# A change to a kernel

A Trainium2 kernel in raw Bass. Each change is traced through the code before it is run; then its result is given, and at the end why.

## The inputs

From the reference program:

~~~python
kernel_name = 'mk_gnn_resnorm_d4_gnn_r8_0a070f'
~~~

The reference program's inputs, by name, type and shape:

~~~text
x: float32 [1024, 512]
src: int32 [16384]
dst: int32 [16384]
L0_gnn_W: float32 [512, 512]
L0_gnn_b: float32 [512]
L0_gnn_diffusion_weights: float32 [4]
L1_gnn_W: float32 [512, 512]
L1_gnn_b: float32 [512]
L2_gnn_wc: float32 [512, 512]
L2_gnn_wn: float32 [512, 512]
L2_gnn_bias: float32 [512]
L3_gnn_Ws: float32 [8, 512, 64]
L3_gnn_Wb: float32 [8, 64]
L3_gnn_a_w: float32 [8, 128]
L3_gnn_a_b: float32 [8]
~~~

## The kernel

This version passes the check below. Parts that the changes do not touch are left out, as marked.

~~~python
from contextlib import ExitStack
import concourse.bass as bass
from concourse import mybir
# ... lines 4 to 9 stand in the diff
P = 128
N = 1024
D = 512
E = 16384
NT = N // P
KT = D // P
HALF = 512
H = 8
DH = D // H
STEPS = 3
EPS = 1e-5
SLOPE = 0.2
GROUP = 256
NG = E // GROUP
NC = GROUP // P
# ... lines 25 to 30 left out
WSCALE = 64.0
ASCALE = 1.0 / 32
EXACT = 2048.0
YW = 2 * (DH + 1)
OS = 9
VMAX, WXMAX = 3.5, 120.0
QMAX, QMIN = 8e6, 1e-30
LN16 = 2.772588722239781
CA = 2
HT = NT // 2 - 1
# ... lines 41 to 46 stand in the diff
    with ExitStack() as ctx:
        def sb(name, shape, dt):
            return ctx.enter_context(nc.sbuf_tensor(name, shape, dt))
        def sem(name):
            return ctx.enter_context(nc.semaphore(name))
        ps = ctx.enter_context(nc.psum_tensor("ps", [P, NT, HALF], F32))
        c32 = sb("c32", [P, NT, N], F32)
        cst = sb("cst", [P, NT, N], F16)
        cts = sb("cts", [P, NT, N], F16)
        adj = sb("adj", [P, NT, N], F16)
        xcur = sb("xcur", [P, NT, D], F32)
        acc = sb("acc", [P, NT, D], F32)
        ub = acc[:].rearrange("p a b -> p (a b)").rearrange("p (q v n) -> p q v n", q=2, v=2)
        xTs = sb("xTs", [P, 2, KT, N], F16)
        xT32 = xTs[:].rearrange("p v k n -> p (v k n)").bitcast(F32).rearrange("p (k n) -> p k n", k=KT)
        big = sb("big", [P, 4 * 2 * KT * D + 4 * NT * D], F16)
# ... lines 63 to 71 left out
        wx = cts[:].rearrange("p a b -> p (a b)").bitcast(F32).rearrange("p (a b) -> p a b", a=NT)
        SLOT = {"W0": 0, "W1": 1, "wc": 2, "wn": 3, "W3": 0}
        c_left = adj
# ... lines 75 to 91 stand in the diff
        ones16 = sb("ones16", [P, P], F16)
        ones_b = sb("ones_b", [1, P], F16)
        sel = sb("sel", [H, H + 1, P], F16)
        epsc = sb("epsc", [P, 1], F32)
# ... lines 96 to 108 left out
        row_i = sb("row_i", [NG, 2], I32)
        width = sb("width", [NG, 1], F32)
        top = sb("top", [NG, 1], F32)
# ... lines 112 to 120 stand in the diff
        f_flag = sb("f_flag", [1, 2], F32)
        iota_n = cflat[:, 0:N]
        oh_far = cflat[:, N:2 * N]
# ... lines 124 to 134 left out
        nan = sb("nan", [P, NT], F32)
        st = sb("st", [P, 2, 6], F32)
        mv = sb("mv", [P, 2, 2], F32)
        std = sb("std", [P, NT], F32)
        rstd = sb("rstd", [P, NT], F32)
        nmr = sb("nmr", [P, NT], F32)
        abT = sb("abT", [P, KT, VCOL + H], F32)
        wa = sb("wa", [P, 2, KT, VCOL + H], F16)
        wbc = sb("wbc", [P, KT], F32)
# ... lines 144 to 166 stand in the diff
        T, EX, PR = (tep[:, 2 * i:2 * i + 2, :] for i in range(3))
        oT = tep[0:DH + 1, 6, :]
        att = tep[:, 7, 0:HALF].rearrange("p (t d) -> p t d", d=DH)
# ... lines 170 to 173 left out
        S = Semaphores()
        def settle(pool):
            pool.wait_ge(S["const_ready"], 13)
# ... lines 177 to 192 left out
        def _(sp):
# ... lines 194 to 197 left out
            sp.dma_start(xT32, xT.rearrange("(k p) n -> p k n", p=P)).then_inc(S["xT_in"], 16)
            sp.dma_start(w0raw, W0.rearrange("(k p) n -> p k n", p=P)).then_inc(S["w_in0"], 16)
            sp.dma_start(b0f, b0.rearrange("(a d) -> a d", a=1)).then_inc(S["early_in"], 16)
            sp.dma_start(dwb[:], dw.rearrange("(a d) -> a d", a=1).broadcast_to([P, STEPS + 1])).then_inc(S["early_in"], 16)
            sp.dma_start(xcur[:], x.rearrange("(t p) d -> p t d", p=P)).then_inc(S["x_in"], 16)
# ... lines 203 to 208 stand in the diff
            flat = abT[:].rearrange("p k c -> p (k c)")
            for q in range(2):
                for u in range(2):
                    c0 = VCOL * u + q
                    sp.dma_start(flat[q * DH:(q + 1) * DH, c0:c0 + 3 * step + 1:step],
                                 aw.rearrange("(j q) (u p) -> q u p j", q=2, p=DH)[q, u],
                                 allow_slow_non_contiguous=True).then_inc(S["small_in"], 16)
            sp.wait_ge(S["h_done"], NT)
            for n, w in enumerate((W1T, wc, wn, W3, W3T)):
# ... lines 218 to 228 stand in the diff
            pool.iota(first_i[:, 1, :].rearrange("p (q two) -> p q two", two=2), [[-1, NQ], [0, 2]],
                      base=N - WIN0, channel_multiplier=0).then_inc(S["cols"], 1)
            pool.memset(zero[:], 0.0).then_inc(S["cols"], 1)
            pool.memset(id32[:], 0.0).then_inc(S["const_ready"], 1)
# ... lines 233 to 267 left out
            for layer in range(3):
                with pool.Fori(0, NT) as t:
                    pool.wait_ge(S["x_ready"], t + (layer * NT + 1))
                    settle(pool)
                    pool.tensor_tensor(cur[:, 1, 1, t, :], xcur[:, t, :], cur[:, 1, 0, t, :],
                                       ALU.subtract).then_inc(S["x_lo"], 1)
# ... lines 274 to 283 stand in the diff
                    pool.wait_ge(S["y_hi"], t + 1)
                    settle(pool)
                    pool.tensor_tensor(yh[:, t, 1], yf[:, i].rearrange("p h e d -> p h (e d)"), yh[:, t, 0],
                                       ALU.subtract).then_inc(S["y_lo"], 1)
# ... lines 288 to 294 stand in the diff
                    for q in range(2):
# ... lines 296 to 317 stand in the diff
                return act.activation(o, i, ACT.Copy, scale=scale, **kw)
            act.wait_ge(S["cols"], 3)
            for half in range(2):
                part = c32[:, half * (NT // 2):(half + 1) * (NT // 2), :].rearrange("p a n -> p (a n)")
                copy(part, zero[:].broadcast_to([P, NT // 2 * N])).then_inc(S["c32z"], 1)
# ... lines 323 to 337 left out
            def distances(i):
                if i >= 2:
                    act.wait_ge(S["lo_act"], i - 1)
                for c in range(QC):
                    act.activation(square[:, i % 2, c, :], iota_lo[:], ACT.Square,
                                   bias=chunks(nslo[:], mine[i])[:, c:c + 1]).then_inc(S["lo_square"], 1)
            def lo_hots(i):
# ... lines 345 to 348 left out
                act.activation(hot_lo[:, q % RING, :], square[:, i % 2].rearrange("p c n -> p (c n)"), ACT.Relu,
                               scale=-1.0, bias=1.0).then_inc(S["lo_act"], 1)
# ... lines 351 to 391 left out
            def z_hi(layer, t, i):
                if layer == 2:
                    act.wait_ge(S["uvc_done"], t + 1)
                    act.wait_ge(S["y_lo"], t + 1)
# ... lines 396 to 401 stand in the diff
                    act.wait_ge(S["z_done"], t + (layer * NT + 1))
                    copy(cur[:, 0, 0, t, :], ps[:, 4 + i, :], 1 / WSCALE).then_inc(S["z_hi"], 1)
            act.activation(std[:, 0:1], epsc[:], ACT.Sqrt).then_inc(S["warm"], 1)
            act.wait_ge(S["warm"], 1)
            for layer in range(3):
# ... lines 407 to 431 left out
                z_hi(layer, NT - 2, 0)
# ... lines 433 to 455 stand in the diff
                    act.wait_ge(S["u_done"], h + 1)
                    copy(ub[:, q], ps[:, 0:4, :].rearrange("p (v a) n -> p v (a n)", v=2)).then_inc(S["ub_ready"], 1)
                def exps(h, q, j):
# ... lines 459 to 461 left out
                    act.activation(EX[:, j % 2, :], T[:, j % 2, :], ACT.Exp,
                                   bias=vc[:, 1, bass.ds(j * H + h, 1)]).then_inc(S["e_ready"], 1)
# ... lines 464 to 468 left out
                with act.Fori(0, H // 2) as hp:
                    for q in range(2):
                        h = hp * 2 + q
                        for j in range(NT):
                            exps(h, q, j)
# ... lines 474 to 492 stand in the diff
            def three(bank, lhs, rhs, start=True, stop=True):
                for k in range(KT):
# ... lines 495 to 497 left out
            def part(bank, lhs, rhs, k, n, start=True, stop=True):
# ... lines 499 to 517 left out
            def h_part(t, k):
# ... lines 519 to 521 left out
                bank = ps[:, h_bank(t), :]
# ... lines 523 to 601 left out
            def attention_vectors():
                pe.wait_ge(S["w_in5"], 16)
                pe.wait_ge(S["small_in"], SMALL)
                for k in range(KT):
                    for j in range(KT):
                        mm(ps[:, 7, k * 64:k * 64 + VCOL + H], stage[:, 0, j, k * P:(k + 1) * P], abT[:, j, :],
                           start=j == 0, stop=j == KT - 1)
                for v in range(2):
# ... lines 610 to 615 stand in the diff
            for k in range(1, STEPS + 1):
# ... lines 617 to 635 left out
                if k == 1:
# ... lines 637 to 643 stand in the diff
                free(NT - 1)
                step(NT - 1, False)
            def per_tile(layer, products, before_last=None):
                pe.wait_ge(S["y_ready"], layer * NT + 6)
                products(0, 0)
                with pe.Fori(0, NT // 2 - 2) as r:
                    for i in (1, 0):
                        t = r * 2 + (2 - i)
                        transposes(layer, t + 1, 1 - i)
                        products(t, i)
                transposes(layer, NT - 2, 0)
                pe.wait_ge(S["xT_in2"], layer * NT + NT - 2)
                transposes(layer, NT - 1, 1)
                products(NT - 3, 1)
                if before_last is not None:
                    before_last()
                products(NT - 2, 0)
# ... lines 661 to 709 left out
            def products3(t, i):
                product(2, "W3", 4 + i, "wx_done", "wx_in", t + 1, t)
# ... lines 712 to 722 stand in the diff
                for half in range(2):
                    ins = three(ps[0:VCOL + H, 6 + half, :], lambda k: [wa[:, v, k, :] for v in range(2)],
# ... lines 725 to 748 stand in the diff
                ins.then_inc(S["w_done"], 1)
                with pe.Fori(0, H) as h:
# ... lines 751 to 779 left out
                with pe.Fori(0, H // 2) as hp:
                    for q in range(2):
# ... lines 782 to 791 left out
                                u_spread(h + 1)
# ... lines 793 to 827 stand in the diff
            dve.sem_inc(S["p_ready"], 2)
            dve.sem_inc(S["back_free"], 1)
            dve.sem_inc(S["z_lo"], 2)
            dve.sem_inc(S["alpha_in"], 2)
            dve.sem_inc(S["wx_in"], 2)
            dve.sem_inc(S["left_t"], 1)
# ... lines 834 to 843 stand in the diff
                links[0] += 1
                ins.then_inc(S["link"], 1)
                dve.wait_ge(S["link"], links[0])
# ... lines 847 to 1024 left out
            ts(flags[:, 1:2], f_flag[:, 1:2], EXACT, None, ALU.is_gt).then_inc(S["big_in"], 1)
            link(ts(abT[:], ps[:, 7, 0:256].rearrange("p (k c) -> p k c", c=64)[:, :, 0:VCOL + H], WSCALE, None, ALU.mult))
# ... lines 1027 to 1032 stand in the diff
                for i in range(2):
                    products_in1(r * 2 + i, i)
# ... lines 1035 to 1052 left out
            def total2(t):
                dve.wait_ge(S["gather2_done"], t + 1)
                stt(xcur[:, t, :], ps[:, t, :], gsc[:, bass.ds(t, 1)], xcur[:, t, :],
                    ALU.mult, ALU.add).then_inc(S["y_ready"], 1)
            norm_loop(2, total2)
            def wx_evict(t, i):
# ... lines 1059 to 1125 stand in the diff
                    ins.then_inc(S["glink"], 1)
                    dve.wait_ge(S["glink"], glinks[0])
# ... lines 1128 to 1174 left out
                def head_out(h):
# ... lines 1176 to 1184 left out
                    xs = xcur[:, :, bass.ds(h * DH, DH)]
# ... lines 1186 to 1195 left out
                            weights(h, j)
                        head_out(h)
# ... lines 1198 to 1259 stand in the diff
    from concourse.bass_utils import run_bass_kernel_spmd
# ... lines 1261 to 1278 left out
~~~

## The check

Each version is built for the chip and then run in the instruction-level simulator with its race detector on. The run must end, and the outputs must be finite and agree with the reference within bounds. A version can fail by a data race, a semaphore race, a deadlock, NaN or inf, wrong values, a read of memory that it has not written, or a refusal by the build. The simulator fills memory that was never written with NaN and refuses most reads of bytes that still belong to an earlier tile.

## Change 1, to the kernel above

~~~diff
--- before.py
+++ after.py
@@ -4,6 +4,7 @@
 from concourse.alu_op_type import AluOpType as ALU
 F32 = mybir.dt.float32
 F16 = mybir.dt.float16
+BF16 = mybir.dt.bfloat16
 I32 = mybir.dt.int32
 ACT = mybir.ActivationFunctionType
 AX = mybir.AxisListType.X
@@ -41,6 +42,13 @@
 VCOL = 32
 BSCALE = 64.0
 BASE_IN, LO_IN, HI_IN, REL_IN, F_LO_IN, NEG_IN, PLACE_IN, BAD_IN, F_KEY_IN = range(3, 12)
+BIG = 2.0 ** 40
+HALVES = H // 4
+CZ, AHEAD = 4, 4
+DENSE_BANK = (6, 7, 0, 1, 2, 3, 4, 5, 6, 7, 0, 1, 6, 7, 0, 1)
+DENSE_BEFORE = {8: 0, 9: 1, 10: 2, 11: 3, 12: 8, 13: 9, 14: 10, 15: 11}
+EARLY = 4
+LAST_BANKS = ((0, 3), (3, 6), (6, NT))
 def window(q):
     return q + WIN0
 def build(nc, x, xT, src, dst, W0, b0, dw, W1T, b1, wc, wn, b2, W3, W3T, b3, b3T, aw, ab, out):
@@ -75,17 +83,18 @@
         ct_left = acc[:].rearrange("p a b -> p (a b)").bitcast(F16).rearrange("p (a n) -> p a n", a=NT)
         y0 = 2 * KT * D
         yh = big[:, y0:y0 + NT * 2 * H * YW].rearrange("p (t v h n) -> p t v h n", t=NT, v=2, h=H)
-        yq = [b.rearrange("p (t v n) -> p t v n", t=NT, v=2) for b in
-              (big[:, 0:NT * 2 * YW], big[:, y0 + NT * 2 * H * YW:y0 + NT * 2 * (H + 1) * YW])]
         yf = acc[:].rearrange("p a b -> p (a b)")[:, 0:2 * H * YW].rearrange(
             "p (q h e d) -> p q h e d", q=2, h=H, e=2)
-        cz = (adj, ct_left)
-        xflat = xTs[:].rearrange("p v k n -> p (v k n)").bitcast(F32)
-        uf = xflat[:, 0:2 * N].rearrange("p (q n) -> p q n", q=2)
-        uf0 = acc[:].rearrange("p a b -> p (a b)")[:, 2 * H * YW:2 * H * YW + N]
+        xT16 = xTs[:].rearrange("p v k n -> p (v k n)").rearrange("p (a n) -> p a n", a=NT)
+        cz = (adj, ct_left, xT16, cts)
+        uf = big[:, 0:2 * KT * D].bitcast(F32).rearrange("p (q n) -> p q n", q=2)
         OW = OS * (DH + 1)
-        comb = xflat[:, 2 * N:2 * N + 2 * OW].rearrange("p (q t d) -> p q t d", q=2, t=OS)
-        attf = xflat[:, 2 * N + 2 * OW:2 * N + 2 * OW + D].rearrange("p (t d) -> p t d", d=DH)
+        cfree = c32[:].rearrange("p a n -> p (a n)")
+        dense_end = NT * H * (DH + 1)
+        dense = cfree[:, 0:dense_end].rearrange("p (t h d) -> p t h d", t=NT, h=H)
+        above = cfree[:, dense_end:dense_end + AHEAD * N // 2].bitcast(BF16).rearrange("p (b n) -> p b n", b=AHEAD)
+        comb = cfree[:, dense_end + AHEAD * N // 2:dense_end + AHEAD * N // 2 + 2 * OW].rearrange(
+            "p (q t d) -> p q t d", q=2, t=OS)
         iota_lo = sb("iota_lo", [P, P], F16)
         id32 = sb("id32", [P, P], F32)
         id16 = sb("id16", [P, P], F16)
@@ -112,9 +121,10 @@
         base = sb("base", [NG, 1], F32)
         first_i = sb("first_i", [1, 3, NG], I32)
         zero = sb("zero", [P, 1], F32)
-        nslo = sb("nslo", [P, NG, NC], F32)
-        key16 = sb("key16", [P, NG, NC], F16)
-        lo16 = sb("lo16", [P, NG, NC], F16)
+        early = sb("early", [P, 2 * NG * NC], F32)
+        nslo = early[:, 0:NG * NC].rearrange("p (g c) -> p g c", c=NC)
+        key16 = early[:, NG * NC:3 * NG * NC // 2].bitcast(F16).rearrange("p (g c) -> p g c", c=NC)
+        lo16 = early[:, 3 * NG * NC // 2:2 * NG * NC].bitcast(F16).rearrange("p (g c) -> p g c", c=NC)
         far = spare[:, 3 * D:3 * D + NC * NG].rearrange("p (g c) -> p g c", c=NC)
         far_at = sb("far_at", [P, 2], F32)
         flags = sb("flags", [1, 4], I32)
@@ -144,23 +154,27 @@
         abc = sb("abc", [H, 1], F32)
         crow = sb("crow", [H, 3], F32)
         vc = sb("vc", [P, 2, NT * H], F32)
+        uT = vc[0:H * NT].rearrange("p a n -> p (a n)")
         wxh = xTs[:].rearrange("p v k n -> p (v k n)").bitcast(F32)[:, 0:2 * NT * (DH + 1)].rearrange(
             "p (q t d) -> p q t d", q=2, t=NT)
         rden = sb("rden", [P, 2, 4], F32)
-        nv = sb("nv", [P, NT, H], F32)
+        vb = sb("vb", [P, NT, H], F32)
+        uc = sb("uc", [P, H, NT], F32)
+        abb = sb("abb", [P, H], F32)
+        crowb = sb("crowb", [P, H], F32)
+        u_rows = nc.dram_tensor("u_rows", (H, N), F32).ap()
         qc = sb("qc", [P, H, OS], F32)
         rdf = sb("rdf", [P, 2, OS], F32)
         ln16 = sb("ln16", [P, 1], F32)
-        st8 = sb("st8", [P, NT, 12], F32)
+        st8 = early[:, 0:18 * NT].rearrange("p (t s) -> p t s", t=NT)
         mv8 = sb("mv8", [P, NT, 2], F32)
-        mcol = sb("mcol", [P, NT, H], F32)
+        mcol = uc[:].rearrange("p h t -> p (h t)").rearrange("p (t h) -> p t h", t=NT)
         wm = sb("wm", [P, NT], F32)
         lim = sb("lim", [P, 4], F32)
         rows = tep[0:H]
         zrow, mrow, _, _, z0, vrow, qrow = (rows[:, i, :] for i in range(7))
         urow = rows[:, 2:4, :]
         wrow = qrow
-        usf = rows[:, 7, :].bitcast(F16).rearrange("p (v n) -> p v n", v=2)
         seen, most = tep[:, 2, :], tep[:, 3, :]
         us = adj[0:H].rearrange("p a b -> p (a b)")[:, 0:4 * N].rearrange(
             "p (v a n) -> p v a n", v=2, a=2)
@@ -203,6 +217,7 @@
             for i, b in enumerate((b1, b2, b3)):
                 sp.dma_start(bb[:, i, :], b.rearrange("(a d) -> a d", a=1).broadcast_to([P, D])).then_inc(S["small_in"], 16)
             sp.dma_start(wbc[:], b3T).then_inc(S["small_in"], 16)
+            sp.dma_start(abb[:], ab.rearrange("(a h) -> a h", a=1).broadcast_to([P, H])).then_inc(S["small_in"], 16)
             sp.dma_start(abc[:], ab.rearrange("(h a) -> h a", a=1)).then_inc(S["small_in"], 16)
             sp.wait_ge(S["const_ready"], 10)
             step = VCOL + H + 2
@@ -218,11 +233,17 @@
                 if n >= 2:
                     sp.wait_ge(S["w_lo"], n - 1)
                 sp.dma_start(stage[:, n % 2], w.rearrange("(k p) n -> p k n", p=P)).then_inc(S[f"w_in{n + 1}"], 16)
+            sp.wait_ge(S["uT_in"], 1)
+            sp.dma_start(u_rows.rearrange("h (t p) -> (h t) p", p=P), uT).then_inc(S["u_kept"], 16)
+            sp.wait_ge(S["u_kept"], 16)
+            sp.wait_ge(S["wx_done"], NT)
+            for h in range(2):
+                sp.dma_start(uf[:, h], u_rows[h:h + 1].broadcast_to([P, N])).then_inc(S[f"uf_in{h}"], 16)
             for t in range(NT):
                 sp.wait_ge(S["out_odd" if t % 2 else "out_even"], t // 2 + 1)
                 sp.dma_start(out.rearrange("(t p) d -> t p d", p=P)[t], xcur[:, t, :]).then_inc(S["out_done"], 16)
             sp.wait_ge(S["out_done"], 16 * NT)
-        SMALL = 16 * 9
+        SMALL = 16 * 10
         @block.gpsimd
         def _(pool):
             pool.iota(row_i[:, 0:1], [[0, 1]], base=0, channel_multiplier=1).then_inc(S["cols"], 1)
@@ -274,10 +295,6 @@
                     if layer < 2:
                         pool.tensor_tensor(xcur[:, t, :], xcur[:, t, :], bb[:, layer, :],
                                            ALU.add).then_inc(S["xb_ready"], 1)
-                if layer == 1:
-                    pool.wait_ge(S["gather1_done"], NT)
-                    for t in range(NT):
-                        pool.tensor_scalar(cst[:, t, :], cst[:, t, :], -1.0, None, ALU.mult).then_inc(S["neg_ready"], 1)
             with pool.Fori(0, NT // 2) as r:
                 for i in range(2):
                     t = r * 2 + i
@@ -288,7 +305,7 @@
             pool.wait_ge(S["mode"], 1)
             with pool.If(flag(pool, 2)):
                 pool.wait_ge(S["wx_in"], NT + 2)
-                pool.wait_ge(S["uf_ready"], 2)
+                pool.wait_ge(S["uv_done"], 1)
                 pool.memset(wxh[:, :, :, DH:DH + 1], 1.0).then_inc(S["ones_wxh"], 1)
                 pool.wait_ge(S["ones_wxh"], 1)
                 with pool.Fori(0, H // 2) as hp:
@@ -296,22 +313,6 @@
                         h = hp * 2 + q
                         pool.wait_ge(S["back_done"], h + 1)
                         pool.tensor_copy(wxh[:, q, :, 0:DH], wx[:, :, bass.ds(h * DH, DH)]).then_inc(S["wxh_ready"], 1)
-            with pool.Else():
-                def attend(h, q):
-                    pool.wait_ge(S["att_in"], h + 2)
-                    pool.wait_ge(S["den_ready"], h * 2 + 2)
-                    settle(pool)
-                    pool.tensor_tensor(attf, comb[:, q, 0:NT, 0:DH],
-                                       rdf[:, q, 0:NT].unsqueeze(2).broadcast_to([P, NT, DH]),
-                                       ALU.mult).then_inc(S["att_ready"], 1)
-                    pool.wait_ge(S["att_ready"], h + 1)
-                    settle(pool)
-                    xs = xcur[:, :, bass.ds(h * DH, DH)]
-                    pool.tensor_tensor(xs, xs, attf, ALU.add).then_inc(S["att_in"], 1)
-                with pool.Fori(0, H // 2 - 1) as hp:
-                    for q in range(2):
-                        attend(hp * 2 + q, q)
-                attend(H - 2, 0)
         @block.scalar
         def _(act):
             def copy(o, i, scale=1.0, **kw):
@@ -396,6 +397,9 @@
                     for e, f in enumerate((1.0, SLOPE)):
                         act.activation(yf[:, i, :, e, DH], ps[:, 2 + i, VCOL:VCOL + H], ACT.Exp, scale=f / WSCALE,
                                        bias=ln16[:]).then_inc(S["exp_in"], 1)
+                    if isinstance(t, int) and t == NT - 1:
+                        act.wait_ge(S["uc_in"], NT)
+                        act.activation(qc[:, :, 0:NT], uc[:], ACT.Exp, scale=1 - SLOPE).then_inc(S["q_in"], 1)
                     act.wait_ge(S["y_ready3"], t + 1)
                     copy(yh[:, t, 0], yf[:, i].rearrange("p h e d -> p h (e d)")).then_inc(S["y_hi"], 1)
                 else:
@@ -433,23 +437,10 @@
                 if layer < 2:
                     z_hi(layer, NT - 1, 1)
             act.sem_inc(S["e_ready"], 2)
-            act.wait_ge(S["uv_in"], 1)
-            act.activation(qrow, z0, ACT.Exp, scale=1 - SLOPE).then_inc(S["q_row"], 1)
-            def uf_evict(h, q):
-                act.wait_ge(S["uf_done"], h + 1)
-                act.wait_ge(S["cz_ready"], h * NT + NT)
-                copy(uf[:, q], ps[:, 0:2, :].rearrange("p a n -> p (a n)")).then_inc(S["uf_ready"], 1)
-            def y_head(h, q):
-                act.wait_ge(S["head_done"], h + 1)
-                copy(yq[q], yh[:, :, :, bass.ds(h, 1), :].rearrange("p t v h n -> p t v (h n)")).then_inc(S["yq_ready"], 1)
-            act.wait_ge(S["uf_done"], 1)
-            copy(uf0, ps[:, 0:2, :].rearrange("p a n -> p (a n)")).then_inc(S["uf_ready"], 1)
             z_hi(2, NT - 1, 1)
-            act.wait_ge(S["wx_done"], NT)
-            uf_evict(1, 1)
+            act.wait_ge(S["uT_done"], 1)
+            copy(uT, ps[0:H * NT, 2, 0:P]).then_inc(S["uT_in"], 1)
             act.wait_ge(S["y_lo"], NT + 2)
-            y_head(0, 0)
-            y_head(1, 1)
             act.wait_ge(S["mode"], 1)
             with act.If(flag(act, 2)):
                 def u_copy(h, q):
@@ -474,19 +465,42 @@
                             if j == 3:
                                 u_copy(h + 1, 1 - q)
                         o_evict(h)
+                act.activation(std[:, 0:1], epsc[:], ACT.Sqrt).then_inc(S["warm"], 1)
+                act.wait_ge(S["warm"], 3)
+                act.wait_ge(S["mv8_in"], NT)
+                act.activation(std[:], mv8[:, :, 1], ACT.Sqrt, bias=epsc[:]).then_inc(S["std8"], 1)
+                act.wait_ge(S["scale8"], 1)
+                for t in range(0, NT, 2):
+                    act.activation(xcur[:, t, :], xcur[:, t, :], ACT.Identity, bias=nmr[:, t:t + 1], scale=rstd[:, t:t + 1]).then_inc(S["out_even"], 1)
             with act.Else():
-                with act.Fori(0, H // 2 - 1) as hp:
-                    for q in range(2):
-                        h = hp * 2 + q
-                        uf_evict(h + 2, q)
-                        y_head(h + 2, q)
-            act.activation(std[:, 0:1], epsc[:], ACT.Sqrt).then_inc(S["warm"], 1)
-            act.wait_ge(S["warm"], 3)
-            act.wait_ge(S["mv8_in"], NT)
-            act.activation(std[:], mv8[:, :, 1], ACT.Sqrt, bias=epsc[:]).then_inc(S["std8"], 1)
-            act.wait_ge(S["scale8"], 1)
-            for t in range(0, NT, 2):
-                act.activation(xcur[:, t, :], xcur[:, t, :], ACT.Identity, bias=nmr[:, t:t + 1], scale=rstd[:, t:t + 1]).then_inc(S["out_even"], 1)
+                act.activation(std[:, 0:1], epsc[:], ACT.Sqrt).then_inc(S["warm"], 1)
+                def dense_evict(i):
+                    act.wait_ge(S["dense_done"], i + 1)
+                    copy(dense[:, i // 2, i % 2 * 4:i % 2 * 4 + 4, :].rearrange("p h d -> p (h d)"),
+                         ps[:, DENSE_BANK[i], 0:4 * (DH + 1)]).then_inc(S["dense_act"], 1)
+                evicted = 0
+                for h in range(H):
+                    act.wait_ge(S[f"uf_in{h % 2}"], 16 * (h // 2 + 1))
+                    for j in range(NT):
+                        n = h * NT + j
+                        if n >= AHEAD:
+                            act.wait_ge(S["cz_ready"], n - AHEAD + 1)
+                        act.activation(above[:, n % AHEAD, :], uf[:, h % 2], ACT.Relu, scale=BIG,
+                                       bias=vb[:, j, h:h + 1]).then_inc(S["above_in"], 1)
+                        if n % 3 == 2 and evicted < 2 * NT:
+                            dense_evict(evicted)
+                            evicted += 2
+                    if h + 2 < H:
+                        act.wait_ge(S["above_in"], (h + 1) * NT)
+                        act.dma_start(uf[:, h % 2], u_rows[h + 2:h + 3].broadcast_to([P, N])).then_inc(S[f"uf_in{h % 2}"], 16)
+                act.wait_ge(S["warm"], 3)
+                for b, (t0, t1) in enumerate(LAST_BANKS):
+                    act.wait_ge(S["mv8_in"], t1)
+                    act.activation(std[:, t0:t1], mv8[:, t0:t1, 1], ACT.Sqrt, bias=epsc[:]).then_inc(S["std8"], 1)
+                    act.wait_ge(S["scale8"], b + 1)
+                    for t in range(t0 + t0 % 2, t1, 2):
+                        act.activation(xcur[:, t, :], xcur[:, t, :], ACT.Identity, bias=nmr[:, t:t + 1],
+                                       scale=rstd[:, t:t + 1]).then_inc(S["out_even"], 1)
         @block.tensor
         def _(pe):
             mm = pe.matmul
@@ -610,6 +624,10 @@
                     for j in range(KT):
                         ins = mm(ps[0:H, 7, 256:257], abT[:, j, VCOL * v:VCOL * v + H], wbc[:, j:j + 1],
                                  start=v == 0 and j == 0, stop=v == 1 and j == KT - 1)
+                for v in range(2):
+                    for j in range(KT):
+                        ins = mm(ps[:, 7, 264:264 + H], wbc[:, j:j + 1].broadcast_to([P, P]), abT[:, j, VCOL * v:VCOL * v + H],
+                                 start=v == 0 and j == 0, stop=v == 1 and j == KT - 1)
                 pe.transpose(ps[0:1, 7, 320:320 + P], far_at[:, 1:2], id32[:]).then_inc(S["wa_done"], 1)
             pe.wait_ge(S["h_lo"], NT)
             pe.wait_ge(S["h_hi"], NT)
@@ -637,7 +655,7 @@
                     pe.wait_ge(S["inv_r"], 1)
                 elif k == STEPS:
                     pe.wait_ge(S["wa_lo"], 1)
-                    pe.wait_ge(S["crow_r"], 1)
+                    pe.wait_ge(S["crow_r"], 2)
                     pe.wait_ge(S["big_in"], 1)
                     transposes(0, 0, 0)
                     transposes(0, 1, 1)
@@ -712,11 +730,6 @@
                 pe.wait_ge(S["nv_in"], t + 1)
                 pe.wait_ge(S["exp_in"], t * 2 + 2)
                 three(ps[:, 2 + i, 0:VCOL + H], cols(xTs, t), lambda k: [wa[:, v, k, :] for v in range(2)]).then_inc(S["uvc_done"], 1)
-            def uf_spread(h):
-                for a in range(2):
-                    for v in range(2):
-                        ins = mm(ps[:, a, :], sel[:, h, :], usf[:, v, a * HALF:(a + 1) * HALF], start=v == 0, stop=v == 1)
-                ins.then_inc(S["uf_done"], 1)
             def scores_rows():
                 pe.wait_ge(S["xT_in2"], 3 * NT)
                 pe.wait_ge(S["y_ready"], 3 * NT)
@@ -725,24 +738,37 @@
                                 lambda k: [xTs[:, v, k, half * HALF:(half + 1) * HALF] for v in range(2)])
                 ins.then_inc(S["uv_done"], 1)
             pe.wait_ge(S["wa_lo"], 1)
-            per_tile(2, products3, scores_rows)
-            pe.wait_ge(S["usf_in"], 2)
-            uf_spread(0)
+            def dense_part(i, j):
+                t, half = i // HALVES, i % HALVES
+                for v in range(2):
+                    ins = mm(ps[:, DENSE_BANK[i], 0:4 * (DH + 1)], cst[:, j, t * P:(t + 1) * P],
+                             yh[:, j, v, 4 * half:4 * half + 4, DH + 1:YW],
+                             start=j == 0 and v == 0, stop=j == NT - 1 and v == 1)
+                if j == NT - 1:
+                    ins.then_inc(S["dense_done"], 1)
+            def pad(bank):
+                mm(ps[:, bank, 2 * YW:3 * YW], sel[:, H, :], sel[:, 0:2, 0:DH + 1], start=True, stop=True)
+            per_tile(2, products3)
             products3(NT - 1, 1)
-            pe.wait_ge(S["uf_ready"], 1)
-            uf_spread(1)
-            pe.wait_ge(S["q_row"], 1)
-            pe.wait_ge(S["nv_in"], NT - 1 + 2)
-            pe.wait_ge(S["exp_in"], 2 * (NT - 1) + 2)
-            for t in range(NT):
-                ins = pe.transpose(ps[:, 2, t * H:(t + 1) * H], qrow[:, t * P:(t + 1) * P], id32[0:H, 0:H])
-            ins.then_inc(S["q_done"], 1)
+            pad(7)
+            for j in range(NT - 1):
+                pe.wait_ge(S["y_hi"], j + 1)
+                pe.wait_ge(S["y_lo"], j + 3)
+                for i in range(EARLY):
+                    dense_part(i, j)
+            pe.wait_ge(S["uc_in"], NT)
+            pe.wait_ge(S["nv_in"], NT + 2)
+            pe.transpose(ps[0:H * NT, 2, 0:P], uc[:].rearrange("p h t -> p (h t)"), id32[:]).then_inc(S["uT_done"], 1)
             pe.wait_ge(S["lim_in"], 1)
             pe.transpose(ps[0:1, 3, P:2 * P], lim[:, 0:1], id32[:]).then_inc(S["lim_done"], 1)
+            pe.wait_ge(S["y_hi"], NT)
+            pe.wait_ge(S["y_lo"], NT + 2)
+            for i in range(EARLY):
+                dense_part(i, NT - 1)
             pe.wait_ge(S["mode"], 1)
             with pe.If(flag(pe, 2)):
+                scores_rows()
                 pe.wait_ge(S["wx_in"], NT + 2)
-                pe.wait_ge(S["uf_ready"], 2)
                 pe.wait_ge(S["w_row"], 1)
                 for j in range(NT):
                     ins = pe.transpose(ps[:, 0, j * H:(j + 1) * H], wrow[:, j * P:(j + 1) * P], id32[0:H, 0:H])
@@ -793,35 +819,34 @@
                         back(h)
             with pe.Else():
                 pe.wait_ge(S["wx_in"], NT + 2)
-                pe.wait_ge(S["uv_in"], 1)
-                for b in (4, 7):
-                    mm(ps[:, b, 2 * YW:3 * YW], sel[:, H, :], usf[:, 0, 0:YW], start=True, stop=True)
-                pe.wait_ge(S["y_lo"], NT + 2)
-                pe.wait_ge(S["y_hi"], NT)
-                pe.wait_ge(S["neg_ready"], NT)
-                pe.wait_ge(S["q_in"], 1)
-                def head(h, q, following):
-                    if following:
-                        pe.wait_ge(S["uf_ready"], h + 2)
-                        uf_spread(h + 2)
-                    pe.wait_ge(S["cz_ready"], h * NT + 3 * NT)
-                    pe.wait_ge(S["comb_ready"], h * 2 + 2)
-                    pe.wait_ge(S["yq_ready"], h + 1)
+                pe.wait_ge(S["uT_in"], 1)
+                pad(4)
+                for i in range(EARLY, 2 * NT):
+                    if i in DENSE_BEFORE:
+                        pe.wait_ge(S["dense_act" if i % 2 == 0 else "dense_dve"], DENSE_BEFORE[i] // 2 + 1)
+                    for j in range(NT):
+                        dense_part(i, j)
+                def head(h):
+                    q = h % 2
+                    pe.wait_ge(S["cz_ready"], (h + 1) * NT)
+                    if h == 0:
+                        pe.wait_ge(S["dense_act"], 4)
+                        pe.wait_ge(S["dense_dve"], 3)
+                    elif h == 1:
+                        pe.wait_ge(S["dense_act"], 7)
+                        pe.wait_ge(S["dense_dve"], 7)
+                    else:
+                        pe.wait_ge(S["comb_ready"], 2 * (h - 1))
                     for t in range(NT):
                         o = ps[:, 2 + 3 * q + t // 3, t % 3 * YW:(t % 3 + 1) * YW]
                         for j in range(NT):
                             for v in range(2):
-                                mm(o, cz[q][:, j, t * P:(t + 1) * P], yq[q][:, j, v, :],
-                                   start=j == 0 and v == 0, stop=False)
-                            for v in range(2):
-                                ins = mm(o[:, DH + 1:YW], cst[:, j, t * P:(t + 1) * P], yq[q][:, j, v, DH + 1:YW],
-                                         start=False, stop=j == NT - 1 and v == 1)
-                    ins.then_inc(S["head_done"], 1)
-                with pe.Fori(0, H // 2 - 1) as hp:
-                    for q in range(2):
-                        head(hp * 2 + q, q, True)
-                head(H - 2, 0, False)
-                head(H - 1, 1, False)
+                                ins = mm(o, cz[h % CZ][:, j, t * P:(t + 1) * P], yh[:, j, v, h, :],
+                                         start=j == 0 and v == 0, stop=j == NT - 1 and v == 1)
+                        if t == NT - 1 or h == H - 1 and t % 3 == 2:
+                            ins.then_inc(S["head_done"], 1)
+                for h in range(H):
+                    head(h)
         @block.vector
         def _(dve):
             stt, ts, tt = dve.scalar_tensor_tensor, dve.tensor_scalar, dve.tensor_tensor
@@ -834,10 +859,6 @@
             dve.sem_inc(S["y_lo"], 2)
             dve.sem_inc(S["nv_in"], 2)
             dve.sem_inc(S["exp_in"], 4)
-            dve.sem_inc(S["cz_ready"], 2 * NT)
-            dve.sem_inc(S["comb_ready"], 4)
-            dve.sem_inc(S["att_in"], 2)
-            dve.sem_inc(S["head_done"], 2)
             dve.sem_inc(S["most_free"], 1)
             links = [0]
             def link(ins):
@@ -1027,6 +1048,7 @@
             link(dve.tensor_copy(wa[:, 0], abT[:]))
             tt(wa[:, 1], abT[:], wa[:, 0], ALU.subtract).then_inc(S["wa_lo"], 1)
             tt(crow[:, 0:1], ps[0:H, 7, 256:257], abc[:], ALU.add).then_inc(S["crow_r"], 1)
+            tt(crowb[:], ps[:, 7, 264:264 + H], abb[:], ALU.add).then_inc(S["crow_r"], 1)
             norm_loop(0, total0, products_in1)
             products_in1(1, 1)
             with dve.Fori(1, NT // 2) as r:
@@ -1059,67 +1081,48 @@
                 dve.wait_ge(S["wx_done"], t + 1)
                 stt(wx[:, t, :], ps[:, 4 + i, :], 1 / WSCALE, bb[:, 2, :], ALU.mult, ALU.add).then_inc(S["wx_in"], 1)
                 dve.wait_ge(S["exp_in"], t * 2 + 6)
-                ts(nv[:, t, :], ps[:, 2 + i, VCOL:VCOL + H], -1 / WSCALE, None, ALU.mult).then_inc(S["nv_in"], 1)
+                stt(uc[:, :, bass.ds(t, 1)].rearrange("p h a -> p (h a)"), ps[:, 2 + i, 0:H], 1 / WSCALE, crowb[:],
+                    ALU.mult, ALU.add).then_inc(S["uc_in"], 1)
+                ts(vb[:, t, :], ps[:, 2 + i, VCOL:VCOL + H], BIG / WSCALE, None, ALU.mult).then_inc(S["nv_in"], 1)
                 dve.wait_ge(S["wx_in"], t + 3)
                 tt(yf[:, i, :, :, 0:DH], wx[:, t, :].rearrange("p (h d) -> p h d", h=H).unsqueeze(2).broadcast_to([P, H, 2, DH]),
                    yf[:, i, :, :, DH:DH + 1].broadcast_to([P, H, 2, DH]), ALU.mult).then_inc(S["y_ready3"], 1)
                 dve.tensor_reduce(wm[:, bass.ds(t, 1)], wx[:, t, :], AX, ALU.max, apply_absolute_value=True).then_inc(S["wm_in"], 1)
-            def mask(h, q, j, u=None):
-                if j == 0:
-                    dve.wait_ge(S["uf_ready"], h + 1)
-                    dve.wait_ge(S["head_done"], h + 1)
-                stt(cz[q][:, j, :], uf[:, q] if u is None else u, nv[:, j, bass.ds(h, 1)], c32[:, j, :],
-                    ALU.is_gt, ALU.mult).then_inc(S["cz_ready"], 1)
-            with dve.Fori(0, NT // 2 - 1) as r:
+            uv = ps[:, 6:8, :].rearrange("p a n -> p (a n)")
+            with dve.Fori(0, NT // 2) as r:
                 for i in range(2):
                     wx_evict(r * 2 + i, i)
-            uv = ps[:, 6:8, :].rearrange("p a n -> p (a n)")
-            dve.wait_ge(S["uv_done"], 1)
-            ts(z0, uv[0:H], 1 / WSCALE, crow[:, 0:1], ALU.mult, ALU.add).then_inc(S["uv_in"], 1)
-            dve.wait_ge(S["uv_in"], 1)
-            dve.tensor_copy(usf[:, 0], z0).then_inc(S["usf_in"], 1)
-            dve.wait_ge(S["usf_in"], 1)
-            tt(usf[:, 1], z0, usf[:, 0], ALU.subtract).then_inc(S["usf_in"], 1)
-            wx_evict(NT - 2, 0)
-            dve.wait_ge(S["nv_in"], NT + 1)
-            mask(0, 0, 0, uf0)
-            mask(0, 0, 1, uf0)
-            wx_evict(NT - 1, 1)
+            dve.memset(qc[:, :, NT:OS], 1.0).then_inc(S["qz"], 1)
             dve.wait_ge(S["wm_in"], NT)
             dve.wait_ge(S["nv_in"], NT + 2)
             dve.tensor_reduce(lim[:, 1:2], wm[:], AX, ALU.max).then_inc(S["lim_a"], 1)
-            dve.tensor_reduce(lim[:, 2:3], nv[:].rearrange("p t h -> p (t h)"), AX, ALU.max, apply_absolute_value=True).then_inc(S["lim_a"], 1)
-            mask(0, 0, 2, uf0)
+            dve.tensor_reduce(lim[:, 2:3], vb[:].rearrange("p t h -> p (t h)"), AX, ALU.max, apply_absolute_value=True).then_inc(S["lim_a"], 1)
             dve.wait_ge(S["lim_a"], 2)
             ts(lim[:, 0:1], lim[:, 1:2], 1 / WXMAX, None, ALU.mult).then_inc(S["lim_a"], 1)
-            dve.wait_ge(S["q_done"], 1)
-            dve.memset(qc[:, :, NT:OS], 1.0).then_inc(S["qz"], 1)
-            dve.tensor_copy(qc[:, :, 0:NT], ps[:, 2, 0:NT * H].rearrange("p (t h) -> p h t", h=H)).then_inc(S["q_in"], 1)
-            mask(0, 0, 3, uf0)
             dve.wait_ge(S["lim_a"], 3)
-            stt(lim[:, 0:1], lim[:, 2:3], 1 / VMAX, lim[:, 0:1], ALU.mult, ALU.max).then_inc(S["lim_a"], 1)
+            stt(lim[:, 0:1], lim[:, 2:3], 1 / (VMAX * BIG), lim[:, 0:1], ALU.mult, ALU.max).then_inc(S["lim_a"], 1)
             dve.wait_ge(S["q_in"], 1)
             dve.wait_ge(S["qz"], 1)
+            dve.wait_ge(S["lim_a"], 4)
             dve.tensor_reduce(lim[:, 1:2], qc[:].rearrange("p h t -> p (h t)"), AX, ALU.max).then_inc(S["lim_a"], 1)
             dve.tensor_reduce(lim[:, 3:4], qc[:].rearrange("p h t -> p (h t)"), AX, ALU.min).then_inc(S["lim_a"], 1)
-            mask(0, 0, 4, uf0)
             dve.wait_ge(S["lim_a"], 6)
             stt(lim[:, 0:1], lim[:, 1:2], 1 / QMAX, lim[:, 0:1], ALU.mult, ALU.max).then_inc(S["lim_a"], 1)
             ts(lim[:, 2:3], lim[:, 3:4], QMIN, None, ALU.is_lt).then_inc(S["lim_a"], 1)
-            mask(0, 0, 5, uf0)
             dve.wait_ge(S["lim_a"], 8)
             stt(lim[:, 0:1], lim[:, 2:3], 2.0, lim[:, 0:1], ALU.mult, ALU.max).then_inc(S["lim_in"], 1)
-            mask(0, 0, 6, uf0)
             dve.wait_ge(S["lim_done"], 1)
             link(dve.tensor_reduce(lim[0:1, 1:2], ps[0:1, 3, P:2 * P], AX, ALU.max))
             link(stt(lim[0:1, 2:3], f_flag[:, 1:2], 1 / EXACT, lim[0:1, 1:2], ALU.mult, ALU.max))
             ts(flags[:, 2:3], lim[0:1, 2:3], 1.0, None, ALU.is_gt).then_inc(S["mode"], 1)
-            mask(0, 0, NT - 1, uf0)
+            before_branch = links[0]
             dve.wait_ge(S["mode"], 1)
             with dve.If(flag(dve, 2)):
                 dve.wait_ge(S["y_lo"], NT + 2)
-                dve.wait_ge(S["yq_ready"], 2)
-                dve.wait_ge(S["q_in"], 1)
+                dve.wait_ge(S["u_kept"], 16)
+                dve.wait_ge(S["uv_done"], 1)
+                ts(z0, uv[0:H], 1 / WSCALE, crow[:, 0:1], ALU.mult, ALU.add).then_inc(S["uv_in"], 1)
+                dve.wait_ge(S["uv_in"], 1)
                 glinks = [0]
                 def glink(ins):
                     glinks[0] += 1
@@ -1198,62 +1201,112 @@
                 dve.wait_ge(S["att_added"], H)
                 for t in range(NT):
                     dve.bn_stats(st8[:, t, 0:6], xcur[:, t, 0:D - DH]).then_inc(S["st8_in"], 1)
+                for t in range(NT):
+                    dve.bn_stats(st8[:, t, 6:12], xcur[:, t, D - DH:D]).then_inc(S["st8_in"], 1)
+                dve.drain()
+                for t in range(NT):
+                    dve.bn_aggr(mv8[:, t, :], st8[:, t, 0:12]).then_inc(S["mv8_in"], 1)
+                dve.wait_ge(S["std8"], 1)
+                link(dve.reciprocal(rstd[:], std[:]))
+                link(tt(rstd[:], rstd[:], nan[:], ALU.add))
+                stt(nmr[:], mv8[:, :, 0], -1.0, rstd[:], ALU.mult, ALU.mult).then_inc(S["scale8"], 1)
+                dve.wait_ge(S["scale8"], 1)
+                for t in range(1, NT, 2):
+                    ts(xcur[:, t, :], xcur[:, t, :], rstd[:, t:t + 1], nmr[:, t:t + 1], ALU.mult, ALU.add).then_inc(S["out_odd"], 1)
             with dve.Else():
-                def combine(h, q, n):
+                links[0] = before_branch
+                def mask(h, j):
+                    n = h * NT + j
+                    if j == 0 and h >= CZ:
+                        dve.wait_ge(S["head_done"], h - CZ + 1)
+                    dve.wait_ge(S["above_in"], n + 1)
+                    tt(cz[h % CZ][:, j, :], above[:, n % AHEAD, :], cst[:, j, :], ALU.min).then_inc(S["cz_ready"], 1)
+                def dense_evict(i):
+                    dve.wait_ge(S["dense_done"], i + 1)
+                    dve.tensor_copy(dense[:, i // 2, i % 2 * 4:i % 2 * 4 + 4, :].rearrange("p h d -> p (h d)"),
+                                    ps[:, DENSE_BANK[i], 0:4 * (DH + 1)]).then_inc(S["dense_dve"], 1)
+                def combine(h):
+                    q = h % 2
                     o = ps[:, 2 + 3 * q:5 + 3 * q, 0:3 * YW].rearrange("p a (b d) -> p a b d", b=3)
                     c = comb[:, q].rearrange("p (a b) d -> p a b d", a=3)
-                    if n == 0:
-                        dve.wait_ge(S["head_done"], h + 3)
-                        dve.wait_ge(S["att_in"], h + 1)
-                        qh = qc[:, bass.ds(h, 1), :].rearrange("p o (a b) -> p (o a) b", a=3)
-                        tt(c, o[:, :, :, 0:DH + 1], qh.unsqueeze(3).broadcast_to([P, 3, 3, DH + 1]),
-                           ALU.mult).then_inc(S["comb_ready"], 1)
-                    if n == 1:
-                        dve.wait_ge(S["comb_ready"], h * 2 + 5)
-                        tt(c, c, o[:, :, :, DH + 1:YW], ALU.subtract).then_inc(S["comb_ready"], 1)
-                    if n == 2:
-                        dve.wait_ge(S["comb_ready"], h * 2 + 6)
-                        ts(rdf[:, q], comb[:, q, :, DH], 1e-37, None, ALU.max).then_inc(S["den_ready"], 1)
-                    if n == 3:
-                        dve.wait_ge(S["den_ready"], h * 2 + 1)
-                        dve.reciprocal(rdf[:, q], rdf[:, q]).then_inc(S["den_ready"], 1)
+                    qh = qc[:, h, :].rearrange("p (a b) -> p a b", a=3)
+                    dve.wait_ge(S["head_done"], h + 1)
+                    if h >= 2:
+                        dve.wait_ge(S["att_in"], 2 * (h - 1))
+                    tt(c, o[:, :, :, 0:DH + 1], qh.unsqueeze(3).broadcast_to([P, 3, 3, DH + 1]),
+                       ALU.mult).then_inc(S["comb_ready"], 1)
+                    dve.wait_ge(S["comb_ready"], 2 * h + 1)
+                    tt(c, c, o[:, :, :, DH + 1:YW], ALU.subtract).then_inc(S["comb_ready"], 1)
+                    dve.wait_ge(S["comb_ready"], 2 * h + 2)
+                    full = comb[:, q, 0:NT, :]
+                    tt(full, full, dense[:, :, h, :], ALU.add).then_inc(S["den_ready"], 1)
+                    dve.wait_ge(S["den_ready"], 3 * h + 1)
+                    ts(rdf[:, q, 0:NT], comb[:, q, 0:NT, DH], 1e-37, None, ALU.max).then_inc(S["den_ready"], 1)
+                    dve.wait_ge(S["den_ready"], 3 * h + 2)
+                    dve.reciprocal(rdf[:, q, 0:NT], rdf[:, q, 0:NT]).then_inc(S["den_ready"], 1)
+                    dve.wait_ge(S["den_ready"], 3 * h + 3)
+                    part = comb[:, q, 0:NT, 0:DH]
+                    tt(part, part, rdf[:, q, 0:NT].unsqueeze(2).broadcast_to([P, NT, DH]), ALU.mult).then_inc(S["att_in"], 1)
+                    dve.wait_ge(S["att_in"], 2 * h + 1)
+                    xs = xcur[:, :, h * DH:(h + 1) * DH]
+                    tt(xs, xs, part, ALU.add).then_inc(S["att_in"], 1)
+                def last_part(b):
+                    h, q = H - 1, (H - 1) % 2
+                    t0, t1 = LAST_BANKS[b]
+                    n = t1 - t0
+                    o = ps[:, 2 + 3 * q + b, 0:n * YW].rearrange("p (t d) -> p t d", t=n)
+                    c = comb[:, q, t0:t1, :]
+                    dve.wait_ge(S["head_done"], H + b)
+                    link(tt(c, o[:, :, 0:DH + 1], qc[:, h, t0:t1].unsqueeze(2).broadcast_to([P, n, DH + 1]), ALU.mult))
+                    link(tt(c, c, o[:, :, DH + 1:YW], ALU.subtract))
+                    link(tt(c, c, dense[:, t0:t1, h, :], ALU.add))
+                    link(ts(rdf[:, q, t0:t1], c[:, :, DH], 1e-37, None, ALU.max))
+                    link(dve.reciprocal(rdf[:, q, t0:t1], rdf[:, q, t0:t1]))
+                    part = c[:, :, 0:DH]
+                    link(tt(part, part, rdf[:, q, t0:t1].unsqueeze(2).broadcast_to([P, n, DH]), ALU.mult))
+                    xs = xcur[:, t0:t1, h * DH:(h + 1) * DH]
+                    link(tt(xs, xs, part, ALU.add))
+                    for t in range(t0, t1):
+                        dve.bn_stats(st8[:, t, 12:18], xcur[:, t, D - DH:D]).then_inc(S["st8_in"], 1)
+                    dve.drain()
+                    for t in range(t0, t1):
+                        dve.bn_aggr(mv8[:, t, :], st8[:, t, :]).then_inc(S["mv8_in"], 1)
+                def last_norm(b):
+                    t0, t1 = LAST_BANKS[b]
+                    dve.wait_ge(S["std8"], b + 1)
+                    link(dve.reciprocal(rstd[:, t0:t1], std[:, t0:t1]))
+                    link(tt(rstd[:, t0:t1], rstd[:, t0:t1], nan[:, t0:t1], ALU.add))
+                    stt(nmr[:, t0:t1], mv8[:, t0:t1, 0], -1.0, rstd[:, t0:t1], ALU.mult, ALU.mult).then_inc(S["scale8"], 1)
+                    dve.wait_ge(S["scale8"], b + 1)
+                    for t in range(t0 + (t0 + 1) % 2, t1, 2):
+                        ts(xcur[:, t, :], xcur[:, t, :], rstd[:, t:t + 1], nmr[:, t:t + 1], ALU.mult, ALU.add).then_inc(S["out_odd"], 1)
                 dve.wait_ge(S["y_lo"], NT + 2)
-                dve.wait_ge(S["cz_ready"], 3 * NT)
-                for j in range(NT):
-                    mask(1, 1, j)
-                with dve.Fori(0, H // 2 - 1) as hp:
-                    for q in range(2):
-                        h = hp * 2 + q
+                dve.wait_ge(S["uvc_done"], NT)
+                evicted = 1
+                for h in range(CZ):
+                    for j in range(NT):
+                        mask(h, j)
+                        if (h * NT + j) % 3 == 2 and evicted < 2 * NT:
+                            dense_evict(evicted)
+                            evicted += 2
+                for h in range(H - 2):
+                    combine(h)
+                    if h + CZ < H:
                         for j in range(NT):
-                            mask(h + 2, q, j)
-                            if j < 4:
-                                combine(h, q, j)
-                for n in range(4):
-                    combine(H - 2, 0, n)
-                dve.wait_ge(S["att_in"], H + 1)
+                            mask(h + CZ, j)
+                dve.wait_ge(S["att_in"], 2 * (H - 2))
                 for t in range(NT):
-                    dve.bn_stats(st8[:, t, 0:6], xcur[:, t, 0:D - DH]).then_inc(S["st8_in"], 1)
-                for n in range(4):
-                    combine(H - 1, 1, n)
-                dve.wait_ge(S["den_ready"], 2 * H)
-                last = comb[:, 1, 0:NT, 0:DH]
-                tt(last, last, rdf[:, 1, 0:NT].unsqueeze(2).broadcast_to([P, NT, DH]), ALU.mult).then_inc(S["last_in"], 1)
-                dve.wait_ge(S["last_in"], 1)
-                xs = xcur[:, :, D - DH:D]
-                tt(xs, xs, last, ALU.add).then_inc(S["last_in"], 1)
-                dve.drain()
-            for t in range(NT):
-                dve.bn_stats(st8[:, t, 6:12], xcur[:, t, D - DH:D]).then_inc(S["st8_in"], 1)
-            dve.drain()
-            for t in range(NT):
-                dve.bn_aggr(mv8[:, t, :], st8[:, t, :]).then_inc(S["mv8_in"], 1)
-            dve.wait_ge(S["std8"], 1)
-            link(dve.reciprocal(rstd[:], std[:]))
-            link(tt(rstd[:], rstd[:], nan[:], ALU.add))
-            stt(nmr[:], mv8[:, :, 0], -1.0, rstd[:], ALU.mult, ALU.mult).then_inc(S["scale8"], 1)
-            dve.wait_ge(S["scale8"], 1)
-            for t in range(1, NT, 2):
-                ts(xcur[:, t, :], xcur[:, t, :], rstd[:, t:t + 1], nmr[:, t:t + 1], ALU.mult, ALU.add).then_inc(S["out_odd"], 1)
+                    dve.bn_stats(st8[:, t, 0:6], xcur[:, t, 0:D - 2 * DH]).then_inc(S["st8_in"], 1)
+                combine(H - 2)
+                dve.wait_ge(S["att_in"], 2 * (H - 1))
+                for t in range(NT):
+                    dve.bn_stats(st8[:, t, 6:12], xcur[:, t, D - 2 * DH:D - DH]).then_inc(S["st8_in"], 1)
+                last_part(0)
+                last_norm(0)
+                last_part(1)
+                last_part(2)
+                last_norm(1)
+                last_norm(2)
 def kernel(**inputs):
     import numpy as np
     import concourse.bacc as bacc
~~~

### Trace

1. Hunks in order.
 - Constants: BF16, `BIG`, `CZ=AHEAD=4`, `DENSE_BANK`, `DENSE_BEFORE`, `LAST_BANKS`.
 - Views: `yq` and `attf` go. `cz` becomes four buffers (`adj`, `acc`, `xTs`, `cts`). `uf` moves into `big`. `comb` moves into `c32`, beside the new views `dense` and `above`.
 - Tensors: `early` holds `nslo`/`key16`/`lo16` and later `st8`. `vb`, `uc`, `abb`, `crowb` and DRAM `u_rows` are new. `mcol` aliases `uc`; `uT` aliases `vc`.
 - SP: loads `abb`, stores `uT`, loads `uf`; `SMALL` is 10 DMAs.
 - Pool: negation of `cst` and the Else block go.
 - ACT: `qc` by Exp; Else makes `above`, evicts even dense parts, reloads `uf`, normalises by bank.
 - PE: `crowb` matmul, `pad`, `dense_part`, `uT` transpose, new `head`.
 - DVE: four preset increments removed, `uc`/`vb` in `wx_evict`, new `mask`, `combine`, `last_part`, `last_norm`.

2. Arithmetic. The old sum was q·(cz@y1) − (cz@y2 − cst@y2), with `cst` negated. Now `dense` = cst@y2 with `cst` positive, and `tt(full, full, dense[:, :, h, :], ALU.add)` adds it. The mask is min(relu(BIG·u + BIG·v), count): a positive u+v is lifted far above any count, a negative one gives 0. A fractional result needs u+v near 2^-40, where both branches of the leaky slope agree. `uc` adds `crowb`, built from the same products as `crow`. `lim` divides `vb` by `VMAX * BIG`. The values match.

3. Extents. `dense_end` = 8·8·65 = 4160 floats, `above` adds 2048 (6208), `comb` adds 1170 (7378), under 8192. `uf` takes 4096 F16, which is 2N floats and ends exactly at `y0`. `early` has 256 floats and `st8` takes 144. The small tensors trade about evenly, so space is no issue. `small_in`: 3 + `wbc` + `abb` + `abc` + 4 = 10 DMAs, matching 160.

4. Do the four `cz` buffers still hold live data? `adj` is an old one. `acc` holds `yf`, whose last readers are the ACT copy and the Pool subtract; `dve.wait_ge(S["y_lo"], NT + 2)` covers both. `xTs` is read by products up to `uvc_done` NT, also waited. `cts` is `wx`, read only by earlier DVE instructions on this path, which `dve.wait_ge(S["wm_in"], NT)` covers. All closed. `scores_rows` and `wxh` now live only in the If side.

5. u rows. `uT_done` follows `uc_in` NT and `nv_in` NT+2, so bank 2 is free of the exp and `uc` reads. `wx_evict` waits `exp_in` t·2+6, for t=7 20 = 4 preset + 16. ACT copies out, `uT_in`=1, SP stores 64 rows (h t) of 128, and (h, t p) merges since 8·128 = 1024. SP waits `u_kept` 16, and `wx_done` NT frees W3's slot 0. Head h+2 is loaded by ACT after `above_in` (h+1)·8, so the old row has been read. `uf_in0` reaches 16, 32, 48, 64; the wait is 16·(h//2+1), with one DMA in flight per semaphore, as the Trainium skill's DMA page asks.

6. Can the Exp for `qc` block? ACT waits `uc_in` 8 after issuing the tile 7 exps; DVE's `uc` for tile 7 needs only `exp_in` and `wx_done`, both already on their way. DVE then waits `y_ready3` of nobody. No cycle.

7. Early dense. Parts 0..3 go to banks 6, 7, 0, 1, each its own accumulation group, so no start flag clears another. They follow tile 7's transposes and products in PE order, hence the evictions those needed. For j they wait `y_hi` j+1 and `y_lo` j+3 (2 preset), the right tile. `pad(7)` fills columns 260..389; dense writes 0..259. The Trainium skill's PSUM page says start clears bits and not data, so the pad survives for slot t=8. `pad(4)` comes after `wx_in` NT+2, so bank 4 has been read.

8. Bank reuse. i=8 (bank 6) waits `dense_act` 1, i=9 `dense_dve` 1, i=10 2, i=11 2, i=12 5, i=13 5, i=14 6, i=15 6; each is exactly the previous tenant's eviction. i=4 (bank 2) waits `uT_in`; i=5 (bank 3) comes after `mode`, hence after the lim read. Head 0 (banks 2, 3, 4) needs parts 4, 5, 6: act 4, dve 3. Head 1 (5, 6, 7) needs 7, 12, 13: act 7, dve 7. Head 2 needs `comb_ready` 2, head 7 needs 12. All fit.

9. Does `combine(0)` read `dense` before part 14 is evicted? Part 14 is t=7, heads 0..3. ACT evicts parts 0, 2, …, 14 at n = 2, 5, …, 23. DVE runs masks to n=31 before `combine(0)`, and mask 24 waits `above_in` 25, produced by an ACT instruction after that copy. ACT is strict FIFO by the Trainium skill. Part 15 is DVE's own at n=23, with waits on later ACT and PE work between. Closed.

10. Deadlock over the ring. ACT at n waits `cz_ready` n−3, i.e. mask n−4 done, freeing slot n%4. DVE mask n waits `above_in` n+1. Evictions at n=2: parts 0 and 1, both already complete. n=14: parts 8 and 9, which need evictions of 0 and 1 only. n=20: 12 and 13 need 8 and 9. Masks of heads 0..3 wait on no head. Head 4's mask waits `head_done` 1, which head 0 gives after `cz_ready` 8. Progress holds; at h=7 the last `cz_ready` is 64.

11. Last head. It increments at t=2, 5, 7: `head_done` 8, 9, 10, and `last_part(b)` waits 8+b, reading bank 5+b after PE leaves it. `mv8_in` reaches 3, 6, 8, `std8` and `scale8` 1..3. Even outputs: 0,2 / 4 / 6; odd: 1 / 3,5 / 7, the order SP expects. `st8` 0:6 covers 384 columns after `att_in` 12, 6:12 covers 64 after 14, 12:18 the last 64. `links[0] = before_branch` restores the count in Else.

12. Operand legality. `min` takes BF16 and F16 in SBUF, out F16. Combines have one PSUM input each. The dense moving operand is [P, 4, 65] into a flat 260-column output within one bank; the element counts agree, and the Trainium skill does not state that the shapes must. The `crowb` stationary operand repeats one column with step 0. Relu, Copy and Identity sit in the sqrt set as filler. `uc`'s one-wide rearrange merges a size-1 dim.

13. The unprinted If body could rely on removed increments; that cannot be settled on the printed lines, and the run on ordinary inputs takes Else. The riskiest new access is `combine(0)` reading ACT's part 14, closed by `dve.wait_ge(S["above_in"], n + 1)` at n=24. The forecast is a pass, with the remaining doubt on builder shape checks and the unseen lines.

Verdict before the run: it passes the check (chance of passing: 75 in 100).

### Result

The version passed the check. It also gave the right result on a Trainium2 chip.

## Why change 1 passed

A near version failed with a data race:

~~~text
RaceCondition: Single-core race (core 0)
READ(xcur) without proper synchronization with prior op WRITE(xcur) which is DVE instruction #530, but this READ is only synchronized with DVE instructions through #529.
Prior Instruction I-8752 : DVE TensorTensor wait:S[att_in]>=11 out=[dt.float32@xcur_set+320:[[4096, 128], [512, 8], [1, 64]]] in=[dt.float32@xcur_set+320:[[4096, 128], [512, 8], [1, 64]], dt.float32@c32_set+6793:[[8192, 128], [65, 8], [1, 64]]] op=AluOpType.add  update:S[att_in]++1
Current Instruction I-8753 : DVE BNStats out=[dt.float32@early_set:[[256, 128], [1, 6]]] in=[dt.float32@xcur_set:[[4096, 128], [1, 384]]]  update:S[st8_in]++1
~~~

From that version to this one:

~~~diff
--- before.py
+++ after.py
@@ -1116,4 +1116,5 @@
             link(stt(lim[0:1, 2:3], f_flag[:, 1:2], 1 / EXACT, lim[0:1, 1:2], ALU.mult, ALU.max))
             ts(flags[:, 2:3], lim[0:1, 2:3], 1.0, None, ALU.is_gt).then_inc(S["mode"], 1)
+            before_branch = links[0]
             dve.wait_ge(S["mode"], 1)
             with dve.If(flag(dve, 2)):
@@ -1214,4 +1215,5 @@
                     ts(xcur[:, t, :], xcur[:, t, :], rstd[:, t:t + 1], nmr[:, t:t + 1], ALU.mult, ALU.add).then_inc(S["out_odd"], 1)
             with dve.Else():
+                links[0] = before_branch
                 def mask(h, j):
                     n = h * NT + j
@@ -1293,4 +1295,5 @@
                         for j in range(NT):
                             mask(h + CZ, j)
+                dve.wait_ge(S["att_in"], 2 * (H - 2))
                 for t in range(NT):
                     dve.bn_stats(st8[:, t, 0:6], xcur[:, t, 0:D - 2 * DH]).then_inc(S["st8_in"], 1)
~~~

The easiest place to break is the first statistics after `combine(5)`. `combine(h)` ends with `tt(xs, xs, part, ALU.add).then_inc(S["att_in"], 1)`, so head 5 writes columns 320 to 383 of `xcur` and brings `att_in` to 12. The next work is `dve.bn_stats(st8[:, t, 0:6], xcur[:, t, 0:D - 2 * DH])`, which reads columns 0 to 383 on the same engine. At h = 5 no masks come between, since `h + CZ < H` fails. `dve.wait_ge(S["att_in"], 2 * (H - 2))` waits for exactly 12.

The near version lacks that wait. It also lacks the two `before_branch` lines. By the code, without them `link` in Else would wait for a count that includes the If side's links, but this message does not report that fault. Its message names the pair: I-8752, the add at `xcur_set+320` (5·64) waiting `att_in` 11 and making 12, and I-8753, the `BNStats` over 384 columns. The 11 comes from the multiply before the add, so the read was ordered only through #529, not #530.

The rule is in the message and in the Trainium skill's Vector page: a read directly after a write on this engine needs synchronization, here a semaphore wait, because the pipeline flush after each instruction does not make it safe. The head 6 statistics have the matching wait, `2 * (H - 1)` = 14.

The trace in hindsight. The forecast was right. Step 11 decided the near fault: "`st8` 0:6 covers 384 columns after `att_in` 12" recounts correctly, six heads at two increments each. Step 13 nevertheless ranked `combine(0)` as riskiest.

Step 7's "hence the evictions those needed" rests on left-out lines. No step asks who last read `c32` before `above`, `dense` and `comb` reuse it; those lines are also left out. Step 13's "takes Else" was a guess. The near version's message supports it for that run, since 384 columns are the Else statistics and the If ones take 448. The pass settles the doubt over builder shape checks. The If body was not shown to run.

To carry over. When a Vector chain is reordered so that a reduction directly follows an in-place add on the same engine, count the add's own increment and check that the reduction waits for that value, not the one before it, or that an explicit drain stands between them.
